# A change to a kernel

A Trainium2 kernel in Tile for eight cores. Each change is traced through the code before it is run; then its result is given, and at the end why.

## The inputs

From the reference program:

~~~python
kernel_name = 'mk_xattn_ffn_d1_seqx_r8_073fe8'
~~~

The reference program's inputs, by name, type and shape, before any split over the cores:

~~~text
x: bfloat16 [8, 128, 256]
ctx_512: bfloat16 [8, 128, 64]
L0_xattn_Wq: bfloat16 [256, 256]
L0_xattn_Wkv_expand: bfloat16 [512, 64]
L0_xattn_Wout: bfloat16 [256, 256]
L0_ffn_gate_weight: bfloat16 [8, 256]
L0_ffn_gate_lora_A: bfloat16 [16, 256]
L0_ffn_gate_lora_B: bfloat16 [8, 16]
L0_ffn_gate_up_proj: bfloat16 [8, 256, 256]
L0_ffn_down_proj: bfloat16 [8, 128, 256]
L0_ffn_gup_lora_A: bfloat16 [8, 16, 256]
L0_ffn_gup_lora_B: bfloat16 [8, 256, 16]
L0_ffn_down_lora_A: bfloat16 [8, 16, 128]
L0_ffn_down_lora_B: bfloat16 [8, 256, 16]
~~~

## The kernel

This version passes the check below.

~~~python
import math
from contextlib import ExitStack
import concourse.tile as tile
from concourse import mybir
from concourse.libnrt import (
    PhysicalAddress,
    get_dma_mask_from_physical,
    logical_to_physical_core_id,
)
BF = mybir.dt.bfloat16
F32 = mybir.dt.float32
U32 = mybir.dt.uint32
ALU = mybir.AluOpType
ACTF = mybir.ActivationFunctionType
AX = mybir.AxisListType
NEG = -1.0e30
EPS_HI = 207.0 / 4096.0
def input_shard_spec():
    ax = ("core_a", "core_b", "hbm")
    return {"x": (ax, None, None), "ctx_512": (ax, None, None)}
def kernel(tc, ins, outs):
    nc = tc.nc
    out = outs[0]
    V, S, G, T = nc.vector, nc.scalar, nc.gpsimd, nc.tensor
    with ExitStack() as stack:
        sb = stack.enter_context(tc.sbuf_pool(name="sb", bufs=1))
        ps = stack.enter_context(tc.psum_pool(name="ps", bufs=1))
        def st(shape, dt=BF, name=None):
            return sb.tile(shape, dt, name=name, tag=name)
        def bank(name, tag, dt=F32):
            return ps.tile([128, 512 if dt == F32 else 1024], dt, name=name, tag=tag)
        def mm(o, l, r, start=False):
            T.matmul(o, lhsT=l, rhs=r, start=start, stop=True, skip_group_check=True)
        def evac(eng, o, i):
            if eng is S:
                S.copy(o, i)
            else:
                eng.tensor_copy(o, i)
        x_sb = st([128, 256], name="x_sb")
        ctx_sb = st([128, 64], name="ctx_sb")
        wq_sb = st([128, 2, 256], name="wq_sb")
        wkv_sb = st([128, 4, 64], name="wkv_sb")
        wout_sb = st([128, 2, 256], name="wout_sb")
        gw_sb = st([8, 256], name="gw_sb")
        gA_sb = st([16, 256], name="gA_sb")
        gBT_sb = st([16, 8], name="gBT_sb")
        gup_sb = st([128, 2, 8, 256], name="gup_sb")
        down_sb = st([128, 8, 256], name="down_sb")
        uA_sb = st([128, 256], name="uA_sb")
        uB_sb = st([128, 2, 8, 16], name="uB_sb")
        uBx = st([128, 16, 16], name="uBx")
        dA_sb = st([128, 128], name="dA_sb")
        dB_sb = st([128, 2, 8, 16], name="dB_sb")
        mine = st([128, 256], name="mine")
        every = st([128, 7, 256], name="every")
        ident = st([128, 128], name="ident")
        maskS = st([128, 128], name="maskS")
        maskT = st([128, 128], name="maskT")
        cmat = st([128, 2, 256], name="cmat")
        o256 = st([128, 128], name="o256")
        msk = st([128, 2], F32, name="msk")
        msk2 = st([128, 2], F32, name="msk2")
        iota8 = st([128, 2, 8], F32, name="iota8")
        mhalf = st([128, 1], F32, name="mhalf")
        epc = st([128, 2], name="epc")
        eps = st([128, 1], F32, name="eps")
        vE = st([128, 16, 17], name="vE")
        dAp = st([128, 1152], name="dAp")
        ENG = mybir.EngineType
        with tc.manual_schedule():
            def ld(o, i, slow=False):
                nc.sync.dma_start(out=o, in_=i, allow_slow_non_contiguous=slow)
            ld(x_sb[:], ins["x"][0])
            ld(wkv_sb[:].rearrange("p c l -> p (c l)"), ins["L0_xattn_Wkv_expand"][:, :].rearrange("(p c) l -> p (c l)", p=128))
            ld(wq_sb[:], ins["L0_xattn_Wq"][:, :].rearrange("(c p) h -> p c h", p=128))
            ld(ctx_sb[:], ins["ctx_512"][0])
            ld(wout_sb[:], ins["L0_xattn_Wout"][:, :].rearrange("(c p) h -> p c h", p=128))
            ld(uA_sb[:], ins["L0_ffn_gup_lora_A"][:, :, :].rearrange("e r h -> (e r) h"))
            ld(dA_sb[:], ins["L0_ffn_down_lora_A"][:, :, :].rearrange("e r i -> (e r) i"))
            ld(uBx[:], ins["L0_ffn_gup_lora_B"][:, :, :].rearrange("e (c p) r -> p (e c) r", p=128), slow=True)
            for c in range(2):
                ld(dB_sb[:, c], ins["L0_ffn_down_lora_B"][:, c * 128:(c + 1) * 128, :].rearrange("e p r -> p e r"), slow=True)
            ld(down_sb[:, 6:8], ins["L0_ffn_down_proj"][6:8].rearrange("e i h -> i e h"))
            for hc in range(2):
                ld(gup_sb[:, hc], ins["L0_ffn_gate_up_proj"][:, hc * 128:(hc + 1) * 128, :].rearrange("e p o -> p e o"))
            ld(down_sb[:, 0:6], ins["L0_ffn_down_proj"][0:6].rearrange("e i h -> i e h"))
            S.preload_act_table_set("natural_log_exp_and_others")
            wz = st([128, 128], name="wz")
            V.memset(wz[:], 0.0)
            V.memset(ident[:], 1.0)
            V.memset(maskS[:], 0.0)
            V.memset(maskT[:], 0.0)
            G.affine_select(out=ident[:], in_=ident[:], pattern=[[-1, 128]], compare_op=ALU.is_equal, fill=0.0, base=0, channel_multiplier=1)
            G.affine_select(out=maskS[:], in_=maskS[:], pattern=[[-1, 128]], compare_op=ALU.is_ge, fill=NEG, base=0, channel_multiplier=1)
            G.affine_select(out=maskT[:], in_=maskT[:], pattern=[[1, 128]], compare_op=ALU.is_ge, fill=NEG, base=0, channel_multiplier=-1)
            V.memset(eps[:], 1e-5)
            V.memset(mhalf[:], -0.5)
            V.memset(epc[:, 0:1], EPS_HI)
            V.memset(epc[:, 1:2], 16.0 * math.sqrt(1e-5) - EPS_HI)
            V.memset(vE[:, :, 16:17], 1.0)
            V.memset(o256[:], 1.0 / 256.0)
            for e2 in range(2):
                V.tensor_reduce(out=msk[:, e2:e2 + 1], in_=ident[:].rearrange("p (b e d) -> p e b d", e=2, d=16)[:, e2], axis=AX.XY, op=ALU.add)
            V.memset(cmat[:], -1.0 / 256.0)
            V.tensor_scalar_mul(msk2[:], msk[:], 2.0)
            G.dma_start(out=gw_sb[:], in_=ins["L0_ffn_gate_weight"][:, :])
            G.dma_start(out=gA_sb[:], in_=ins["L0_ffn_gate_lora_A"][:, :])
            G.dma_start(out=gBT_sb[:], in_=ins["L0_ffn_gate_lora_B"][:, :].rearrange("e r -> r e"), allow_slow_non_contiguous=True)
            G.iota(iota8[:], pattern=[[0, 2], [1, 8]], base=0, channel_multiplier=0, allow_small_or_imprecise_dtypes=True)
            G.affine_select(out=cmat[:], in_=cmat[:], pattern=[[128, 2], [-1, 256]], compare_op=ALU.not_equal, fill=255.0 / 256.0, base=0, channel_multiplier=1)
            G.memset(every[:].bitcast(F32), 0.0)
            G.memset(dAp[:].bitcast(F32), 0.0)
            dAm = st([128, 2, 128], name="dAm")
            G.memset(dAm[0:96].bitcast(F32), 0.0)
            gB2 = st([16, 8], name="gB2")
            G.tensor_scalar(out=gB2[:], in0=gBT_sb[:], scalar1=2.0, scalar2=None, op0=ALU.mult)
            cstack = ExitStack()
            cc = cstack.enter_context(tc.collective(replica_groups=[list(range(8))], shared_outs=[every[:]], sems=1))
            bc4 = lambda t: t[:].unsqueeze(1).to_broadcast([128, 4, 128])
            pS, pT = {}, {}
            def warm(o, n):
                for _ in range(n):
                    mm(o, ident[:], ident[:], start=True)
            for j in range(3):
                pS[j] = bank(f"pS{j}", f"s{j}")
                mm(pS[j][:], ident[:], bc4(maskS), start=True)
            pw = bank("p_warm", "m0")
            warm(pw[:, 0:128], 2)
            bs1 = st([128, 6], F32, name="bs1")
            mv1 = st([128, 2], F32, name="mv1")
            lv1 = st([128, 1], F32, name="lv1")
            rs1 = st([128, 1], F32, name="rs1")
            nmean = st([128, 1], name="nmean")
            xc = st([128, 256], name="xc")
            pmean = st([128, 1], name="pmean")
            nb16 = st([128, 1], F32, name="nb16")
            ctxT = st([64, 128], name="ctxT")
            WkT = st([64, 256], name="WkT")
            WvT = st([64, 256], name="WvT")
            WqT = st([128, 2, 256], name="WqT")
            xn = st([128, 256], name="xn")
            xnT = st([128, 256], name="xnT")
            V.bn_stats(out=bs1[:], in_=x_sb[:])
            V.bn_aggr(out=mv1[:], in_=bs1[:])
            S.activation(out=lv1[:], in_=mv1[:, 1:2], func=ACTF.Ln, bias=eps[:])
            S.activation(out=rs1[:], in_=lv1[:], func=ACTF.Exp, scale=-0.5)
            V.tensor_scalar_mul(nmean[:], mv1[:, 0:1], -1.0)
            V.tensor_scalar(out=xc[:], in0=x_sb[:], scalar1=mv1[:, 0:1], scalar2=None, op0=ALU.subtract)
            p_kv = bank("p_kv", "m1", BF)
            for c in range(4):
                T.transpose(p_kv[0:64, c * 128:128 + c * 128], wkv_sb[:, c], ident[:])
            wv = p_kv[0:64, 0:512].rearrange("p (c n) -> p n c", c=4)
            for a in range(2):
                evac(S, WkT[:, a * 128:(a + 1) * 128].rearrange("q (r n c) -> q r n c", r=4, n=8, c=4), wv[:, 0:64].rearrange("q (r a n) c -> q a r n c", r=4, a=2)[:, a])
            V.tensor_scalar(out=xn[:], in0=x_sb[:], scalar1=mv1[:, 0:1], scalar2=rs1[:], op0=ALU.subtract, op1=ALU.mult)
            V.tensor_scalar_mul(pmean[:], nmean[:], -1.0)
            V.tensor_scalar_mul(nb16[:], nmean[:], 1.0 / 16.0)
            p_wq = [bank("p_wq0", "t1", BF), bank("p_wq1", "s3", BF)]
            p_x = bank("p_x", "t0", BF)
            def wqT(hc):
                for oc in range(2):
                    T.transpose(p_wq[hc][:, oc * 128:(oc + 1) * 128], wq_sb[:, oc, hc * 128:(hc + 1) * 128], ident[:])
            T.transpose(p_wq[0][0:64, 512:640], ctx_sb[:], ident[:])
            wqT(0)
            wqT(1)
            for hc in range(2):
                T.transpose(p_x[:, hc * 128:(hc + 1) * 128], xn[:, hc * 128:(hc + 1) * 128], ident[:])
            for hc in range(2):
                T.transpose(p_kv[:, 512 + hc * 128:640 + hc * 128], uA_sb[:, hc * 128:(hc + 1) * 128], ident[:])
            for hc in range(2):
                evac((V, S)[hc], WqT[:, hc].rearrange("p (a r x) -> p a r x", a=2, r=4), p_wq[hc][:, 0:256].rearrange("p (r a x) -> p a r x", r=4, a=2))
            evac(V, ctxT[:], p_wq[0][0:64, 512:640])
            evac(V, xnT[:], p_x[:, 0:256])
            pk = [bank("p_k0", "m0"), bank("p_k1", "s3")]
            for a in range(2):
                mm(pk[a][:, 0:128], WkT[:, a * 128:(a + 1) * 128], ctxT[:], start=True)
            kM = st([128, 2, 2, 128], name="kM")
            for e2 in range(2):
                S.activation(out=kM[:, 0, e2], in_=pk[0][:, 0:128], func=ACTF.Copy, scale=msk[:, e2:e2 + 1])
            V.tensor_tensor(out=kM[:, 1], in0=pk[1][:, 0:128].unsqueeze(1).to_broadcast([128, 2, 128]), in1=msk[:].unsqueeze(2).to_broadcast([128, 2, 128]), op=ALU.mult)
            pq = [bank("p_q0", "t0"), bank("p_q1", "t1")]
            for a in range(2):
                for hc in range(2):
                    mm(pq[a][:, 0:128], WqT[:, hc, a * 128:(a + 1) * 128], xnT[:, hc * 128:(hc + 1) * 128], start=(hc == 0))
            qT = st([128, 2, 128], name="qT")
            for a in range(2):
                evac((S, V)[a], qT[:, a], pq[a][:, 0:128])
            gF = st([128, 2, 8], F32, name="gF")
            gC = st([128, 2, 8], F32, name="gC")
            ghl = st([128, 2, 2, 8], name="ghl")
            gT = st([128, 2, 2, 9], name="gT")
            G.memset(gT[:, 0, :, 8:9], 1.0 / 256.0)
            Wg2 = st([128, 2, 9], name="Wg2")
            p_g0 = p_kv[:].bitcast(F32)[:, 400:416]
            for hc in range(2):
                mm(p_g0[:, hc * 8:hc * 8 + 8], gw_sb[:, hc * 128:(hc + 1) * 128], ident[0:8, 0:8], start=(hc == 0))
                mm(p_g0[:, hc * 8:hc * 8 + 8], gA_sb[:, hc * 128:(hc + 1) * 128], gB2[:])
            T.transpose(p_kv[:, 864:992], dA_sb[:], ident[:])
            evac(V, gF[:].rearrange("p a e -> p (a e)"), p_g0)
            uAT = st([128, 2, 128], name="uAT")
            evac(V, uAT[:].rearrange("p a b -> p (a b)"), p_kv[:, 512:768])
            V.tensor_copy(dAp[:].rearrange("p (e x) -> p e x", x=144)[:, :, 0:16], p_kv[:, 864:992].rearrange("p (e r) -> p e r", r=16))
            evac(G, ghl[:, 0], gF[:])
            G.tensor_tensor(out=ghl[:, 1], in0=gF[:], in1=ghl[:, 0], op=ALU.subtract)
            def dAme(e2):
                G.tensor_scalar(out=dAm[96:128, e2], in0=dA_sb[96:128], scalar1=msk[96:128, e2:e2 + 1], scalar2=None, op0=ALU.mult)
            dAme(0)
            evac(S, WvT[:].rearrange("q (n c) -> q n c", c=4), wv[:, 64:128])
            def t_mask(j, tag):
                pT[j] = bank(f"pT{j}", tag)
                mm(pT[j][:], ident[:], bc4(maskT), start=True)
            pS[3] = bank("pS3", "s3")
            mm(pS[3][:], ident[:], bc4(maskS), start=True)
            for a in range(2):
                for j in range(4):
                    mm(pS[j][:, a * 256:(a + 1) * 256], qT[32 * j:32 * j + 32, a], kM[32 * j:32 * j + 32, a].rearrange("p e k -> p (e k)"))
            negm = st([128, 4, 4], name="negm")
            pj = {}
            def red(j):
                V.tensor_reduce(out=negm[:, j], in_=pS[j][:].rearrange("p (c k) -> p c k", c=4), axis=AX.X, op=ALU.max, negate=True)
            def madd_exp(j):
                for c in range(4):
                    mm(pT[j][:, c * 128:(c + 1) * 128], negm[:, j, c:c + 1].to_broadcast([128, 128]), ident[:])
                pj[j] = st([128, 4, 128], name=f"P{j}")
                S.activation(out=pj[j][:].rearrange("p c k -> p (c k)"), in_=pT[j][:], func=ACTF.Exp, scale=0.25)
            oN = st([128, 16, 16], name="oN")
            rcp = st([128, 16], F32, name="rcp")
            pO = {}
            def pvmm(j):
                if j % 2 == 0:
                    pO[j // 2] = bank(f"pO{j // 2}", ("m1", "t1")[j // 2])
                for c in range(4):
                    h = 4 * (j % 2) + c
                    mm(pO[j // 2][:, h * 17:(h + 1) * 17], pj[j][:, c], vE[:, 4 * j + c], start=(h == 0))
            def pOv(i):
                return pO[i][:, 0:136].rearrange("p (h d) -> p h d", d=17)
            def recip(i):
                V.reciprocal(rcp[:, 8 * i:8 * i + 8], pOv(i)[:, :, 16])
            def norm(i):
                V.tensor_tensor(out=oN[:, 8 * i:8 * i + 8], in0=pOv(i)[:, :, 0:16], in1=rcp[:, 8 * i:8 * i + 8].unsqueeze(2).to_broadcast([128, 8, 16]), op=ALU.mult)
            red(0)
            red(1)
            pT[0] = bank("pT0", "m1")
            for j, t in ((1, "t1"), (2, "t0"), (3, "m0")):
                t_mask(j, t)
            for a in range(2):
                for e2 in range(2):
                    for j in range(4):
                        c = a * 2 + e2
                        mm(pT[j][:, c * 128:(c + 1) * 128], kM[32 * j:32 * j + 32, a, e2], qT[32 * j:32 * j + 32, a], start=(j == 0 and c == 0))
            evac(G, uB_sb[:], uBx[:].rearrange("p (e c) r -> p c e r", c=2))
            p_v = bank("p_v", "s0")
            p_g = p_v[:, 400:512]
            madd_exp(0)
            G.affine_select(out=pj[0][:], in_=pj[0][:], pattern=[[0, 4], [1, 128]], compare_op=ALU.is_ge, fill=0.0, base=0, channel_multiplier=-1)
            madd_exp(1)
            mm(p_v[:, 0:256], ctxT[:], WvT[:], start=True)
            red(2)
            madd_exp(2)
            red(3)
            WoC = st([128, 2, 256], name="WoC")
            p_wc = {}
            def wc(a):
                p_wc[a] = bank(f"p_wc{a}", ("s1", "s0")[a])
                for oc in range(2):
                    mm(p_wc[a][:, 0:256], wout_sb[:, oc, a * 128:(a + 1) * 128], cmat[:, oc], start=(oc == 0))
            p_l = bank("p_l", "s2", BF)
            p_gm = p_l[:].bitcast(F32)[:, 448:456]
            for i in range(2):
                for hc in range(2):
                    mm(p_gm, o256[:], ghl[:, i, hc], start=(i == 0 and hc == 0))
            wc(0)
            madd_exp(3)
            evac(V, vE[:, :, 0:16], p_v[:, 0:256].rearrange("p (h d) -> p h d", d=16))
            V.tensor_tensor(out=gC[:], in0=gF[:], in1=p_gm.unsqueeze(1).to_broadcast([128, 2, 8]), op=ALU.subtract)
            evac(G, gT[:, 0, :, 0:8], gC[:])
            G.tensor_tensor(out=gT[:, 1, :, 0:8], in0=gC[:], in1=gT[:, 0, :, 0:8], op=ALU.subtract)
            dAme(1)
            evac(V, WoC[:, 0], p_wc[0][:, 0:256])
            pvmm(0)
            pvmm(1)
            recip(0)
            norm(0)
            dB2 = st([128, 256], name="dB2")
            uB2 = st([128, 2, 256], name="uB2")
            p_b = bank("p_b", "t0", BF)
            for c in range(2):
                T.transpose(p_b[:, c * 128:128 + c * 128], dB_sb[:, c].rearrange("p e r -> p (e r)"), ident[:])
                T.transpose(p_l[:, 256 + c * 128:384 + c * 128], uB_sb[:, c].rearrange("p e r -> p (e r)"), ident[:])
            wc(1)
            S.activation(out=dB2[:], in_=p_b[:, 0:256], func=ACTF.Copy, scale=2.0)
            evac(S, WoC[:, 1], p_wc[1][:, 0:256])
            S.preload_act_table_set("silu_and_others")
            def uB(e2):
                V.tensor_scalar(out=uB2[:, e2], in0=p_l[:, 256:512], scalar1=msk2[:, e2:e2 + 1], scalar2=None, op0=ALU.mult)
            uB(0)
            pvmm(2)
            p_oT0 = bank("p_oT0", "m0", BF)
            p_s = bank("p_s", "s1", BF)
            plg = p_s[:].bitcast(F32)[:, 500:509]
            p_g2 = p_s[:].bitcast(F32)[:, 400:418]
            oT = st([128, 2, 128], name="oT")
            xT = st([128, 256], name="xT")
            pvmm(3)
            px = bank("px", "s3")
            mm(px[:, 0:256], ident[:], x_sb[:], start=True)
            for i in range(2):
                mm(px[:, 256:257], ident[:], epc[:, i:i + 1])
            mm(px[:, 256:257], ident[:], pmean[:])
            T.transpose(p_oT0[:, 0:128], oN[:, 0:8].rearrange("p h d -> p (h d)"), ident[:])
            for hc in range(2):
                T.transpose(p_s[:, 256 + hc * 128:384 + hc * 128], x_sb[:, hc * 128:(hc + 1) * 128], ident[:])
            px2a = bank("px2a", "t0")
            mm(px2a[:, 0:128], xc[:, 0:128], ident[:], start=True)
            recip(1)
            norm(1)
            evac(V, oT[:, 0], p_oT0[:, 0:128])
            uB(1)
            Dm = st([128, 2, 256], name="Dm")
            Dl = st([128, 2, 256], name="Dl")
            p_d = bank("p_d", "m1")
            for a in range(2):
                for oc in range(2):
                    w = wout_sb[:, oc, a * 128:(a + 1) * 128]
                    mm(p_g2[:, a * 9:a * 9 + 9], w, gT[:, 0, oc], start=(a == 0 and oc == 0))
            mm(p_d[:, 0:256], dAm[:, 0], dB2[:], start=True)
            T.transpose(p_s[:, 0:128], oN[:, 8:16].rearrange("p h d -> p (h d)"), ident[:])
            mm(p_d[:, 256:512], dAm[:, 1], dB2[:])
            def x2mm(a):
                for hc in range(2):
                    mm(px2[hc][:, 0:128], WoC[:, a, hc * 128:(hc + 1) * 128], oT[:, a])
                mm(px[:, 0:256], oT[:, a], WoC[:, a])
            px2 = [px2a, bank("px2b", "t1")]
            mm(px2[1][:, 0:128], xc[:, 128:256], ident[:], start=True)
            x2mm(0)
            evac(V, oT[:, 1], p_s[:, 0:128])
            evac(V, xT[:], p_s[:, 256:512])
            evac(V, Wg2[:].rearrange("p a e -> p (a e)"), p_g2)
            x2mm(1)
            for hc in range(2):
                for i in range(2):
                    mm(plg[:, 0:8], xT[:, hc * 128:(hc + 1) * 128], gT[:, i, hc, 0:8], start=(hc == 0 and i == 0))
            for a in range(2):
                mm(plg, oT[:, a], Wg2[:, a])
            x2T = st([128, 2, 128], name="x2T")
            evac(S, x2T[:, 0], px2[0][:, 0:128])
            evac(V, x2T[:, 1], px2[1][:, 0:128])
            sq = st([128, 257], name="sq")
            ve2 = st([128, 1], F32, name="ve2")
            rs2 = st([128, 1], F32, name="rs2")
            mx = st([128, 8], F32, name="mx")
            ix = st([128, 8], U32, name="ix")
            dz = st([128, 1], F32, name="dz")
            th = st([128, 1], F32, name="th")
            m12 = st([128, 2, 8], F32, name="m12")
            msd = st([128, 2, 8], F32, name="msd")
            wt = st([128, 8], F32, name="wt")
            mh = st([128, 1], name="mh")
            mean2 = st([128, 1], F32, name="mean2")
            x2h = st([128, 128], F32, name="x2h")
            S.activation(out=sq[:], in_=px[:, 0:257], func=ACTF.Square, scale=1.0 / 16.0, bias=nb16[:], accum_out=ve2[:])
            G.tensor_tensor(out=rs2[:], in0=ve2[:], in1=mhalf[:], op=ALU.pow)
            V.max(out=mx[:], in_=plg[:, 0:8])
            V.max_index(out=ix[:], in_max=mx[:], in_values=plg[:, 0:8])
            V.tensor_scalar(out=dz[:], in0=mx[:, 0:1], scalar1=mx[:, 1:2], scalar2=0.5, op0=ALU.subtract, op1=ALU.mult)
            V.tensor_copy(mean2[:], plg[:, 8:9])
            V.tensor_tensor(out=m12[:], in0=iota8[:], in1=ix[:, 0:2].unsqueeze(2).to_broadcast([128, 2, 8]), op=ALU.is_equal)
            V.tensor_tensor(out=msd[:, 0], in0=m12[:, 0], in1=m12[:, 1], op=ALU.add)
            V.tensor_tensor(out=msd[:, 1], in0=m12[:, 0], in1=m12[:, 1], op=ALU.subtract)
            G.tensor_scalar(out=msd[:], in0=msd[:], scalar1=rs2[:], scalar2=0.5, op0=ALU.mult, op1=ALU.mult)
            evac(G, mh[:], mean2[:])
            V.tensor_scalar(out=x2h[:], in0=px[:, 128:256], scalar1=mean2[:], scalar2=None, op0=ALU.add)
            pm = px2[0][:, 256:384]
            for hc in range(2):
                mm(pm, uAT[:, hc], x2T[:, hc], start=(hc == 0))
            mT = st([128, 128], name="mT")
            evac(S, mT[:], pm)
            pgs = [bank(f"pg{q}", t) for q, t in enumerate(("s0", "s1", "t1", "m0"))]
            pu0 = bank("pu0", "s2")
            def gup(q, hc, start=False):
                w = gup_sb[:, hc, 2 * q:2 * q + 2]
                if q:
                    mm(pgs[q][:], x2T[:, hc], w.rearrange("p e o -> p (e o)"), start=start)
                else:
                    mm(pgs[0][:, 0:256], x2T[:, hc], w[:, :, 0:128], start=start)
                    mm(pu0[:, 0:256], x2T[:, hc], w[:, :, 128:256], start=start)
            gup(0, 0, True)
            gup(0, 1)
            mm(pgs[0][:, 0:256], mT[0:32], uB2[0:32, :, 0:128])
            for q in range(1, 4):
                mm(pgs[q][:], mT[32 * q:32 * q + 32], uB2[32 * q:32 * q + 32].rearrange("p e o -> p (e o)"), start=True)
            mm(pu0[:, 0:256], mT[0:32], uB2[0:32, :, 128:256])
            def dm(e2):
                evac(S, Dl[:, e2], p_d[:, e2 * 256:(e2 + 1) * 256])
                G.tensor_tensor(out=Dm[:, e2], in0=Dl[:, e2], in1=down_sb[:, 6 + e2], op=ALU.add)
            for q in (1, 2):
                for hc in range(2):
                    gup(q, hc)
            gup(3, 0)
            sg, hw, ph, hT = {}, {}, {}, {}
            def silu(q):
                sg[q] = st([128, 2, 128], name=f"sg{q}")
                g = pgs[q][:].rearrange("p (e c i) -> p e c i", e=2, c=2)[:, :, 0] if q else pgs[0][:, 0:256].rearrange("p (e i) -> p e i", e=2)
                S.activation(out=sg[q][:], in_=g, func=ACTF.Silu, scale=rs2[:])
            tags = ("t0", "t0", "s0", "s0", "s1", "s2", "s0", "t1")
            pz = None
            def gate(e):
                q, e2 = divmod(e, 2)
                if e2 == 0:
                    hw[q] = st([128, 2, 128], name=f"hw{q}")
                    hT[q] = st([128, 2, 128], name=f"hT{q}")
                V.scalar_tensor_tensor(out=hw[q][:, e2], in0=sg[q][:, e2], scalar=wt[:, e:e + 1], in1=pgs[q][:, e2 * 256 + 128:e2 * 256 + 256] if q else pu0[:, e2 * 128:e2 * 128 + 128], op0=ALU.mult, op1=ALU.mult)
            def tr(e):
                q, e2 = divmod(e, 2)
                if e2 == 0 or q >= 2:
                    ph[e] = bank(f"ph{e}", tags[e], BF)
                else:
                    ph[e] = ph[e - 1]
                o = 0 if q >= 2 else e2 * 128
                T.transpose(ph[e][:, o:o + 128], hw[q][:, e2], ident[:])
            def hTe(e, n=1):
                q, e2 = divmod(e, 2)
                evac(S, hT[q][:, e2:e2 + n].rearrange("p e t -> p (e t)"), ph[e][:, 0:n * 128])
            def z(e):
                mm(pz, dAp[:, e * 128:(e + 1) * 128], hT[e // 2][:, e % 2], start=(e == 0))
            def d(e):
                w = down_sb[:, e] if e < 6 else Dm[:, e - 6]
                mm(py[:, 0:128], hT[e // 2][:, e % 2], w[:, 128:256], start=(e == 0))
                mm(px[:, 0:128], hT[e // 2][:, e % 2], w[:, 0:128])
            dm(0)
            S.activation(out=th[:], in_=dz[:], func=ACTF.Tanh, scale=rs2[:])
            silu(0)
            V.scalar_tensor_tensor(out=wt[:], in0=msd[:, 1], scalar=th[:], in1=msd[:, 0], op0=ALU.mult, op1=ALU.add)
            dm(1)
            silu(1)
            for e in range(2):
                gate(e)
                tr(e)
            gup(3, 1)
            silu(2)
            mm(px[:, 0:128], ident[:], mh[:].to_broadcast([128, 128]))
            py = bank("py", "m1")
            hTe(0, 2)
            for e in (2, 3):
                gate(e)
                tr(e)
            silu(3)
            pz = ph[0][:].bitcast(F32)[:, 256:384]
            z(0)
            z(1)
            d(0)
            hTe(2, 2)
            gate(4)
            tr(4)
            d(1)
            hTe(4)
            gate(5)
            tr(5)
            hTe(5)
            z(2)
            z(3)
            d(2)
            gate(6)
            tr(6)
            hTe(6)
            z(4)
            z(5)
            zT = st([128, 128], name="zT")
            gate(7)
            tr(7)
            hTe(7)
            evac(V, zT[:], pz)
            d(3)
            d(4)
            d(5)
            d(6)
            mm(py[:, 0:128], zT[:], dB2[:, 128:256])
            mm(px[:, 0:128], zT[:], dB2[:, 0:128])
            d(7)
            V.tensor_tensor(out=mine[:, 128:256], in0=py[:, 0:128], in1=x2h[:], op=ALU.add)
            evac(S, mine[:, 0:128], px[:, 0:128])
            n_in = 0
            for arm in tc.SwitchCoreId([mybir.EngineType.Pool], n=128):
                rank = arm.logical % 8
                dst = logical_to_physical_core_id(arm.logical - rank, arm.node_id_4)
                if rank:
                    cc.remote_dma(every[:, rank - 1], mine[:], remote_sem=cc.sems[0], pid=dst % 8, routing_id=PhysicalAddress.from_phys(dst).rid, dma_engine_mask=get_dma_mask_from_physical(arm.pa.phys, dst))
                else:
                    n = 0
                    for r in range(1, 8):
                        src = logical_to_physical_core_id(arm.logical + r, arm.node_id_4)
                        n += bin(get_dma_mask_from_physical(src, dst)).count("1")
                    cc.wait_entry_barrier(synchronizes=[every[:]])
                    cc.wait_inc(cc.sems[0], n, acquire=[every[:]])
            cstack.close()
        nc.sync.dma_start(out=out[0], in_=mine[:])
        nc.sync.dma_start(out=out[1:8].rearrange("r p f -> p r f"), in_=every[:])
~~~

## The check

Each version is built for the chip and then run in the instruction-level simulator with its race detector on. The run must end, and the outputs must be finite and agree with the reference within bounds. A version can fail by a data race, a semaphore race, a deadlock, NaN or inf, wrong values, a read of memory that it has not written, or a refusal by the build. The simulator fills memory that was never written with NaN and refuses most reads of bytes that still belong to an earlier tile. Tile gives a tile its slot at its first write; tiles of one tag take their slots in the order in which the code first writes them, while other ready work may be reordered; a deadlock over slots is found when the kernel is built.

## Change 1, to the kernel above

~~~diff
--- before.py
+++ after.py
@@ -195,11 +195,9 @@
             for hc in range(2):
                 mm(p_g0[:, hc * 8:hc * 8 + 8], gw_sb[:, hc * 128:(hc + 1) * 128], ident[0:8, 0:8], start=(hc == 0))
                 mm(p_g0[:, hc * 8:hc * 8 + 8], gA_sb[:, hc * 128:(hc + 1) * 128], gB2[:])
-            T.transpose(p_kv[:, 864:992], dA_sb[:], ident[:])
             evac(V, gF[:].rearrange("p a e -> p (a e)"), p_g0)
             uAT = st([128, 2, 128], name="uAT")
             evac(V, uAT[:].rearrange("p a b -> p (a b)"), p_kv[:, 512:768])
-            V.tensor_copy(dAp[:].rearrange("p (e x) -> p e x", x=144)[:, :, 0:16], p_kv[:, 864:992].rearrange("p (e r) -> p e r", r=16))
             evac(G, ghl[:, 0], gF[:])
             G.tensor_tensor(out=ghl[:, 1], in0=gF[:], in1=ghl[:, 0], op=ALU.subtract)
             def dAme(e2):
@@ -211,6 +209,7 @@
                 mm(pT[j][:], ident[:], bc4(maskT), start=True)
             pS[3] = bank("pS3", "s3")
             mm(pS[3][:], ident[:], bc4(maskS), start=True)
+            mm(pS[3][:, 0:8], ident[96:128], wz[96:128, 0:8])
             for a in range(2):
                 for j in range(4):
                     mm(pS[j][:, a * 256:(a + 1) * 256], qT[32 * j:32 * j + 32, a], kM[32 * j:32 * j + 32, a].rearrange("p e k -> p (e k)"))
@@ -255,6 +254,8 @@
             G.affine_select(out=pj[0][:], in_=pj[0][:], pattern=[[0, 4], [1, 128]], compare_op=ALU.is_ge, fill=0.0, base=0, channel_multiplier=-1)
             madd_exp(1)
             mm(p_v[:, 0:256], ctxT[:], WvT[:], start=True)
+            p_dA = p_v[:].bitcast(BF)[:, 864:992]
+            T.transpose(p_dA, dA_sb[:], ident[:])
             red(2)
             madd_exp(2)
             red(3)
@@ -276,6 +277,7 @@
             evac(G, gT[:, 0, :, 0:8], gC[:])
             G.tensor_tensor(out=gT[:, 1, :, 0:8], in0=gC[:], in1=gT[:, 0, :, 0:8], op=ALU.subtract)
             dAme(1)
+            V.tensor_copy(dAp[:].rearrange("p (e x) -> p e x", x=144)[:, :, 0:16], p_dA.rearrange("p (e r) -> p e r", r=16))
             evac(V, WoC[:, 0], p_wc[0][:, 0:256])
             pvmm(0)
             pvmm(1)
~~~

### Trace

1. Hunks in order.
(a) The `T.transpose(p_kv[:, 864:992], dA_sb[:], ident[:])` goes: bank tag m1.
(b) The VectorE copy from those bytes into `dAp` goes.
(c) After the `pS[3]` mask there is a new `mm(pS[3][:, 0:8], ident[96:128], wz[96:128, 0:8])`: tag s3, start False.
(d) After the V projection, `p_dA = p_v[:].bitcast(BF)[:, 864:992]` is named and the dA transpose writes it: tag s0.
(e) The `dAp` copy returns, reading `p_dA`, between `dAme(1)` and the `WoC[:, 0]` evacuation.

2. Hunks a and b: who still needs the removed write? `p_kv` bf16 columns 864:992 were read only by the removed copy. The remaining p_kv readers are the WkT copies, `wv[:, 64:128]` (columns inside 0:512), 512:768 for uAT, and `p_g0`. `p_g0` is fp32 columns 400:416, which is bf16 800:832. All of those have their own writers above. The p_g0 group starts with start=True at hc=0, and hc=1 finds clear bits and overwrites. The removed transpose came after this group, so the accumulation does not depend on it.

3. Tag m1 runs p_kv, pT0, pO0, p_d, py. First-write order is unchanged. pT0 now waits on one p_kv reader fewer, while the S read for WvT and the V reads for gF and uAT remain. No wait is lost, because semaphores come from the recorded accesses.

4. Hunk c, operands. Stationary `ident[96:128]` is [32,128] bf16, moving is [32,8] bf16, output is [128,8] fp32 in PSUM. Both operands start at partition 96, the same row position that `qT[96:128]` and `kM[96:128]` use at j=3. Who writes `wz`? `V.memset(wz[:], 0.0)` covers all 128 by 128, before this point. `ident` is finished by the G affine_select.

5. Hunk c, value. The mask matmul `mm(pS[3][:], ident[:], bc4(maskS), start=True)` sets the bits over all 512 columns. The new matmul lacks start, so it adds 0 to columns 0:8. The values stay maskS, either 0 or about -1e30, and no NaN arises since every term is a finite value times zero.

6. Hunk c, row tiles. Could two row tiles write bank s3 at once? The Trainium skill's PSUM page warns that writes from different row tiles of one tiling mode into one bank and quadrant collide. The sequence on s3 is K=128 (all rows), K=32 at row 96, then at a=0, j=3 K=32 at row 96, and a=1, j=3 the same. The full one uses row 96 too, so none is on disjoint rows. The j=0,1,2 matmuls go to s0, s1 and s2. The bank sees only row tile 96 after the mask.

7. Hunk d, space and dtype. p_v is 512 fp32, hence 1024 bf16. 864:992 is bytes 1728 to 1984, fp32 columns 432:496. The V projection occupies 0:256, so they are disjoint. Output and input of the transpose are both bf16. The run has 128 elements, unit step, and starts on a 4-byte boundary, so by the PSUM page each lands at its own address.

8. Hunk d, bits. A 2-byte transpose clears the bank's bits as first_mm does. Is any group open in s0? `mm(p_v[:, 0:256], ctxT[:], WvT[:], start=True)` is a single matmul, complete. Nothing accumulates there until `wc(1)`, whose oc=0 has start=True. Its K=64 rows 0-63 are contained in the K=128 transpose's rows, so these are not two disjoint row tiles either.

9. Bank s0 with VectorE: can the transpose run while `evac(V, vE[:, :, 0:16], ...)` reads? The evacuation is written after the transpose, in the same tile and bank, and Tile serializes two engines on a bank of one tensor. The new `dAp` copy follows the transpose by read-after-write.

10. Hunk e, cycle search over s0: pS0, p_v, p_wc1, pg0. p_wc1 now also waits for the dAp copy. V reaches it after vE, and after gC, which needs `p_gm`; TensorE issues those before wc(0). V's later recip(0) needs pvmm(0) and pvmm(1), both issued before wc(1). The copy needs nothing from wc(1) or later, so the chain is acyclic.

11. `dAp`: G memsets it to zero earlier, and V writes columns e*144 to e*144+16, e=0..7, last 1008:1024 of 1152. Does z(e) read it soon? First z(0) is far below and ordered by dependency. The copy reads all 128 columns of p_dA, each written by the transpose.

12. Weighing: no fault remains. The riskiest new access is the transpose into the live p_v bank; it closes because the projection is one finished start=True matmul and `wc(1)` comes after the copy. The forecast is a pass.

Verdict before the run: it passes the check (chance of passing: 90 in 100).

### Result

The version passed the check.

## Why change 1 passed

A near version failed with a data race:

~~~text
concourse.bass_interp.WorkerRaceCondition: Worker process crashed during simulation: 1 (exit code 1), 2 (exit code 1), 3 (exit code 1), 4 (exit code 1), 5 (exit code 1), 6 (exit code 1), 7 (exit code 1), 8 (exit code 1)
[cut]
~~~

From that version to this one:

~~~diff
--- before.py
+++ after.py
@@ -210,5 +210,5 @@
             pS[3] = bank("pS3", "s3")
             mm(pS[3][:], ident[:], bc4(maskS), start=True)
-            mm(pS[3][:, 0:8], ident[0:32], wz[0:32, 0:8])
+            mm(pS[3][:, 0:8], ident[96:128], wz[96:128, 0:8])
             for a in range(2):
                 for j in range(4):
~~~

The place most likely to break is the new `mm(pS[3][:, 0:8], ident[96:128], wz[96:128, 0:8])`, a K=32 write into bank s3 shortly before the j=3 score matmuls write the same tile from `qT[96:128]` and `kM[96:128]`. The deciding rule is from the Trainium skill's PSUM page: different row tiles must not write one PSUM bank at the same time. Tile gives two TensorE instructions queue order only.

Here every K=32 write to `pS[3]` uses rows 96 to 127, so all of them share one row tile. The full-height mask matmul before them uses those rows too. The product is zero, so the mask values stay.

The near version read `ident[0:32]` and `wz[0:32, 0:8]`, the row tile at 0, while j=3 stayed at 96. Columns 0:8 also lie inside the a=0 output 0:256. The simulator crashed all eight workers with `WorkerRaceCondition`. The versions differ only in the operand rows of this matmul, so the race comes from its row tile meeting the j=3 score matmuls in that bank. The cut message names no pair; the a=0 score matmul, which comes first after it in that bank, is the likely partner.

The moved transpose is safe because the `p_v` projection is a single finished `start=True` matmul on disjoint columns. Its VectorE read is ordered by the tile's dependencies. No chip run was made.

The trace in hindsight. The forecast was right. Step 6 decided it: it asked whether two row tiles meet in s3 and found only row 96 after the mask, which is the operand the near version changed. Step 8's row check for bank s0 also holds.

One step is false. Step 10 lists "s0: pS0, p_v, p_wc1, pg0", but `tags` gives s0 to `ph2` and `ph6` as well, six tiles in all. Both follow pg0, so the no-cycle finding stands.

The bytes 1728 to 1984, fp32 columns 432:496 and the last `dAp` range 1008:1024 recount correctly. The pass settles, for the simulator, the doubt over the transpose placed in the live `p_v` bank.

To carry over. When a matmul with K below 128 is added to a PSUM bank, compare the start partition of its operands with that of the other partial-height matmuls into that bank: different row tiles of one tiling mode, in one bank and quadrant, are not kept apart by queue order, even if the added product is zero.
